# A change to a kernel

A Trainium2 kernel in raw Bass. Each change is traced through the code before it is run; then its result is given, and at the end why.

## The inputs

From the reference program:

~~~python
kernel_name = 'mk_gps_d1_gnn_r8_6fa1f9'
~~~

The reference program's inputs, by name, type and shape:

~~~text
x: float32 [6250, 512]
src: int32 [106250]
dst: int32 [106250]
edge_attr_64: float32 [106250, 64]
L0_gnn_u: float32 [1, 16]
L0_gnn_W1: float32 [576, 1024]
L0_gnn_b1: float32 [1024]
L0_gnn_W2: float32 [1024, 512]
L0_gnn_b2: float32 [512]
L0_mix_W_qkv: float32 [1536, 512]
L0_mix_b_qkv: float32 [1536]
L0_mix_W_out: float32 [512, 512]
L0_mix_b_out: float32 [512]
L0_ffn_Wg: float32 [512, 16]
L0_ffn_bg: float32 [16]
L0_ffn_We: float32 [16, 512, 512]
L0_ffn_be: float32 [16, 512]
~~~

## The kernel

This version passes the check below. Parts that the changes do not touch are left out, as marked.

~~~python
from contextlib import ExitStack
import concourse.bass as bass
from concourse import mybir
ALU = mybir.AluOpType
ACT = mybir.ActivationFunctionType
AX = mybir.AxisListType
F32 = mybir.dt.float32
F32R = mybir.dt.float32r
I32 = mybir.dt.int32
I16 = mybir.dt.int16
P = 128
TOKENS = 6250
DIM = 512
HEADS = 8
HDIM = DIM // HEADS
EDGES = 106250
EDIM = 64
HID = 1024
EXPERTS = 16
CH = DIM // P
QK = 2 * CH
JH = HID // P
BT = 512
FULL = TOKENS // BT
TAIL = TOKENS - FULL * BT
NB = FULL + 1
GT = P // HEADS
EPS = 1e-5
ROWS = 32
NG = FULL * CH + 1
MIX_PARTS = ((0, 8), (8, FULL * CH), (FULL * CH, NG))
TABLES = 5
TROWS = 6400
ECOLS = EDIM + 1
BATCH = 8
SLOTS = 4
LEAD = 3
WHOLE = EDGES // (BATCH * P)
LEFT = [((EDGES - WHOLE * BATCH * P) // P, P), (1, EDGES % P)]
NBATCH = WHOLE + len(LEFT)
def subtiles(n):
    return [min(P, n - s) for s in range(0, n, P)]
def over_blocks(eng, unroll, body):
    looped = (FULL - 1) // unroll
    with eng.Fori(0, looped) as i:
        for k in range(unroll):
            body(i * unroll + k, k, BT, BT)
    for b in range(looped * unroll, NB):
        sizes = [BT] * FULL + [TAIL, 0]
        body(b, b % unroll, sizes[b], sizes[b + 1])
def all_blocks(eng, unroll, body):
    sizes = [BT] * FULL + [TAIL, 0]
    for b in range(NB):
        body(b, b % unroll, sizes[b], sizes[b + 1])
def landed(b, k, unroll, dmas=1):
    return (b - k) * (16 * dmas // unroll) + 16 * dmas
def later_size(b, by):
    sizes = [BT] * FULL + [TAIL] + [0] * by
# ... lines 59 to 66 stand in the diff
class Share:
    def __init__(self, first, counts):
        self.first, self.counts = first, counts
        assert len(counts) == NB
        self.last = first + sum(counts)
    def batches(self, b):
        at = self.first + sum(self.counts[:b])
        return [(at + i, (at + i) % SLOTS) for i in range(self.counts[b])]
    def quads(self, b):
        return [(g, slot, q) for g, slot in self.batches(b) for q in range(len(quads_of(g)))]
def runs_of(sems):
    runs = []
    for n in sorted(sem.num for sem in sems):
        if runs and runs[-1].stop == n:
            runs[-1] = range(runs[-1].start, n + 1)
        else:
            runs.append(range(n, n + 1))
    return runs
def spread(work, slots):
    table = {}
    for i, item in enumerate(work):
        table.setdefault(i * slots // max(1, len(work)), []).append(item)
    return table
def shape_of(g):
    if isinstance(g, int) and g >= WHOLE:
        return LEFT[g - WHOLE]
    return BATCH, P
def quads_of(g):
# ... lines 95 to 101 stand in the diff
    def __init__(self, ctx, nc, c, p_sum):
        self.c, self.p_sum = c, p_sum
        def sb(what, shape, dt=F32):
            return [ctx.enter_context(nc.sbuf_tensor(f"edge_{what}{k}", shape, dt)) for k in range(SLOTS)]
        def sem(what):
            return ctx.enter_context(nc.semaphore(f"edge_{what}"))
        self.attr = sb("attr", [P, BATCH, ECOLS])
        self.dst = sb("dst", [P, BATCH], I32)
        self.dst_all = sb("dst_all", [P, BATCH * P], I16)
        self.dst_f = sb("dst_f", [P, BATCH])
        self.later = sb("later", [P, BATCH])
        self.row_a = sb("row_a", [P, BATCH])
        self.row_b = sb("row_b", [P, BATCH])
        self.row = sb("row", [P, BATCH], I32)
        self.sums = sb("sums", [P, BATCH, ECOLS])
        self.sel = [ctx.enter_context(nc.sbuf_tensor(f"edge_sel{k}", [P, 4, P], F32)) for k in range(2)]
        self.edges_in = [sem(f"edges_in{k}") for k in range(SLOTS)]
        self.ones_set = sem("ones_set")
        self.dst_step = sem("dst_step")
        self.dst_ready = sem("dst_ready")
        self.selected = sem("selected")
        self.summed = sem("summed")
        self.kept = sem("kept")
        self.row_step = sem("row_step")
        self.rows_ready = sem("rows_ready")
        self.sums_free = sem("sums_free")
        self.sems = self.edges_in + [self.ones_set, self.dst_step, self.dst_ready, self.selected, self.summed, self.kept,
                                     self.row_step, self.rows_ready, self.sums_free]
    def load(self, sp, g, k):
        if isinstance(g, int) and g >= NBATCH:
            return
        m, rows = shape_of(g)
        at = g * (BATCH * P) if not isinstance(g, int) else min(g, WHOLE) * BATCH * P + max(0, g - WHOLE) * LEFT[0][0] * P
        if not isinstance(g, int) or g >= SLOTS:
            sp.wait_ge(self.summed, 2 * g - 4)
            sp.sem_inc(self.c.passed, 1)
        sp.dma_start(self.dst[k][0:rows, 0:m],
                     self.c.dst[bass.ds(at, m * rows)].rearrange("(p m) -> p m", m=m)).then_inc(self.edges_in[k], 16)
        sp.dma_start(self.dst_all[k][0:rows, 0:m * rows],
                     self.c.dst16[bass.ds(at, m * rows)].unsqueeze(0).to_broadcast([rows, m * rows])
                     ).then_inc(self.edges_in[k], 16)
        sp.dma_start(self.attr[k][0:rows, 0:m, 0:EDIM],
                     self.c.edge_attr[bass.ds(at, m * rows), :].rearrange("(p m) d -> p m d", m=m)
                     ).then_inc(self.edges_in[k], 16)
    def load_ahead(self, sp, g, k):
        self.load(sp, g + LEAD, (k + LEAD) % SLOTS)
    def begin_sp(self, sp):
        sp.wait_ge(self.ones_set, SLOTS)
    def begin_dve(self, dve):
        for k in range(SLOTS):
            dve.memset(self.attr[k][:, :, EDIM:ECOLS], 1.0).then_inc(self.ones_set, 1)
        dve.sem_inc(self.summed, 2)
    def begin_act(self, act):
        act.sem_inc(self.kept, 2)
    def prepare(self, dve, g, k):
        m, rows = shape_of(g)
        dve.wait_ge(self.edges_in[k], (g - k) * (48 // SLOTS) + 48)
        dve.tensor_scalar(self.dst_f[k][0:rows, 0:m], self.dst[k][0:rows, 0:m], 0.0, None,
                          ALU.add).then_inc(self.dst_step, 1)
        dve.wait_ge(self.dst_step, g + 1)
        dve.tensor_scalar(self.row_a[k][0:rows, 0:m], self.dst_f[k][0:rows, 0:m], self.c.spare[0:rows, :],
                          None, ALU.subtract).then_inc(self.dst_ready, 1)
    def select(self, dve, g, k, q):
        m, rows = shape_of(g)
        if q == 0:
            self.prepare(dve, g, k)
        dve.wait_ge(self.summed, 2 * g + q + 1)
        j0, w = quads_of(g)[q]
        for j in range(w):
            t = j0 + j
            op = dve.scalar_tensor_tensor(
                out=self.sel[q][0:rows, j, 0:rows], in0=self.dst_all[k][0:rows, t:t + m * (rows - 1) + 1:m],
                scalar=self.dst_f[k][0:rows, t:t + 1], in1=self.c.upper[0:rows, 0:rows],
                op0=ALU.is_equal, op1=ALU.mult, accum_out=self.later[k][0:rows, t:t + 1])
        op.then_inc(self.selected, 1)
    def sum_tile(self, pe, g, k, q):
        rows = shape_of(g)[1]
        pe.wait_ge(self.selected, 2 * g + q + 1)
        pe.wait_ge(self.kept, 2 * g + q + 1)
        j0, w = quads_of(g)[q]
# ... lines 182 to 208 left out
    def begin_pool(self, pool):
        pool.sem_inc(self.sums_free, SLOTS - 1)
    def scatter(self, pool, g, k):
        m, rows = shape_of(g)
        for j in range(m):
            tile = g * BATCH + j if g <= WHOLE else WHOLE * BATCH + LEFT[0][0] + j
# ... lines 215 to 225 left out
            if j == TABLES - 1:
                pool.sem_inc(self.sums_free, 1)
    def landed_in(self, sp, t):
        sp.wait_ge(self.c.scattered[t], 16 * uses_of(t, WHOLE * BATCH + sum(m for m, rows in LEFT)))
    def scatter_all(self, pool):
        for g in range(NBATCH):
            self.scatter(pool, g, g % SLOTS)
class Weights:
# ... lines 234 to 239 left out
    def load(self, sp, first=0, last=None):
        for (src, raw, hi, lo), loaded in list(zip(self.items, self.loaded))[first:last]:
            sp.dma_start(raw, src).then_inc(loaded, 16)
# ... lines 243 to 260 left out
class Norm:
# ... lines 262 to 265 left out
        def sem(what):
            self.sems.append(sem_ctx.enter_context(nc.semaphore(f"{name}_{what}")))
            return self.sems[-1]
# ... lines 269 to 290 left out
    def load(self, sp, b, k, n):
        if n == BT:
            sp.dma_start(self.x[k][:, :, :], self.c.x[bass.ds(b * BT, n), :].rearrange("(s p) d -> p s d", p=P)
                         ).then_inc(self.x_in[k], 16)
        else:
            sp.dma_start(self.x[k][0:n, 0, :], self.c.x[bass.ds(b * BT, n), :]).then_inc(self.x_in[k], 16)
# ... lines 297 to 375 left out
        expert_i = ctx.enter_context(nc.sbuf_tensor("expert_i", [1, EXPERTS], I32))
        filled, shaped, converted, biases_in = [
            c.front.enter_context(nc.semaphore(name)) for name in ("filled", "shaped", "converted", "biases_in")]
        block = ctx.enter_context(nc.Block())
        @block.sync
        def _(sp):
            sp.dma_start(dst_i[:, 0:EACH], c.dst[0:P * EACH].rearrange("(p m) -> p m", p=P)).then_inc(biases_in, 16)
            sp.dma_start(dst_i[0:1, EACH:], c.dst[P * EACH:EDGES].rearrange("(a m) -> a m", a=1)).then_inc(biases_in, 16)
            sp.dma_start(c.bias_qk[:, :], c.b_qk).then_inc(biases_in, 16)
            sp.wait_ge(converted, 2)
            sp.dma_start(c.dst16[0:P * EACH].rearrange("(p m) -> p m", p=P), dst_h[:, 0:EACH]).then_inc(biases_in, 16)
            sp.dma_start(c.dst16[P * EACH:EDGES].rearrange("(a m) -> a m", a=1), dst_h[0:1, EACH:]).then_inc(biases_in, 16)
            sp.wait_ge(biases_in, 80)
        @block.gpsimd
        def _(pool):
            pool.memset(c.ident[:, :], 0.0)
            pool.memset(sel_f[:, :, :], 0.0)
            pool.memset(c.upper[:, :], 1.0).then_inc(filled, 1)
            pool.wait_ge(filled, 1)
            pool.affine_select(out=c.ident[:, :], in_=c.ident[:, :], compare_op=ALU.not_equal, fill=1.0, base=0,
                               pattern=[[-1, P]], channel_multiplier=1)
            for first in (0, CH):
                pool.affine_select(out=sel_f[:, :, :], in_=sel_f[:, :, :], compare_op=ALU.not_equal, fill=1.0,
                                   base=-first, pattern=[[-2, 2], [-2 * CH, CH], [-1, 2], [0, HDIM]],
                                   channel_multiplier=1).then_inc(filled, 1)
                pool.wait_ge(filled, 2 if first == 0 else 3)
            pool.affine_select(out=c.upper[:, :], in_=c.upper[:, :], compare_op=ALU.is_ge, fill=0.0, base=0,
                               pattern=[[1, P]], channel_multiplier=-1)
            pool.iota(spare_i[:, :], [[0, 1]], base=TOKENS, channel_multiplier=1)
            pool.iota(feat_i[:, :], [[P, CH]], base=0, channel_multiplier=1)
            pool.iota(expert_i[:, :], [[1, EXPERTS]], base=0, channel_multiplier=0).then_inc(shaped, 1)
        @block.vector
        def _(dve):
            dve.memset(c.gain[:, :], 0.0)
            dve.memset(c.shift[:, :], 0.0)
            dve.memset(c.eps[:, :], EPS)
            dve.memset(c.ones_row[:, :], 1.0)
            dve.wait_ge(biases_in, 48)
            dve.tensor_copy(dst_h[:, 0:EACH], dst_i[:, 0:EACH]).then_inc(converted, 1)
            dve.tensor_copy(dst_h[0:1, EACH:], dst_i[0:1, EACH:]).then_inc(converted, 1)
            dve.wait_ge(shaped, 1)
            dve.tensor_copy(c.sel[:, :, :], sel_f[:, :, :])
            dve.tensor_copy(c.spare[:, :], spare_i[:, :])
            dve.tensor_copy(c.feat[:, :], feat_i[:, :])
            dve.tensor_copy(c.expert_no[:, :], expert_i[:, :]).then_inc(converted, 1)
            dve.wait_ge(converted, 3)
def project_stage(nc, c, edges):
    me = Shared()
    share = Share(EARLY, SHARE_A)
    with ExitStack() as ctx:
        def sb(what, shape, dt=F32):
            return ctx.enter_context(nc.sbuf_tensor(f"pr_{what}", shape, dt))
        def bank(what):
            return ctx.enter_context(nc.psum_tensor(f"pr_{what}", [P, BT], F32))
        def sem(what):
            return c.front.enter_context(nc.semaphore(f"pr_{what}"))
        W3 = 3 * DIM
        RING = 4
        PAIR = 2 * BT
        w_hi = sb("w_hi", [P, CH, W3], F32R)
        w_lo = sb("w_lo", [P, CH, W3], F32R)
        w1_hi = sb("w1_hi", [P, CH, HID], F32R)
        w1_lo = sb("w1_lo", [P, CH, HID], F32R)
        zero = sb("zero", [P, TROWS // P * ECOLS // 5])
        bias_v = sb("bias_v", [P, DIM])
        stage = sb("stage", [P, RING * PAIR + CH * DIM])
        pair = [stage[:, i * PAIR:(i + 1) * PAIR].rearrange("p (o t) -> p o t", o=2) for i in range(RING)]
        v = stage[:, RING * PAIR:RING * PAIR + CH * DIM].rearrange("p (s d) -> p s d", s=CH)
        part = [sb(f"part{k}", [P, QK]) for k in range(2)]
        turn_banks = [bank(f"turn{k}") for k in range(2)]
        v_bank = [bank(f"v_bank{k}") for k in range(2)]
        out_bank = [bank(f"out_bank{k}") for k in range(2)]
        norm = Norm(ctx, c.front, nc, c, "pr_norm", turn_banks)
        weights = Weights(c.front, nc, "pr_w", [
            (c.w_qkv[i * P:(i + 2) * P, :].rearrange("(o p) f -> p o f", p=P),
             stage[:, i * W3:(i + 2) * W3].rearrange("p (o f) -> p o f", o=2), w_hi[:, i:i + 2, :], w_lo[:, i:i + 2, :])
            for i in (0, 2)] + [
            (c.w1[i * P:(i + 2) * P, :].rearrange("(o p) f -> p o f", p=P),
             norm.early[:, i * HID:(i + 2) * HID].rearrange("p (o f) -> p o f", o=2), w1_hi[:, i:i + 2, :],
             w1_lo[:, i:i + 2, :]) for i in (0, 2)])
# ... lines 456 to 466 stand in the diff
                     ).then_inc(tables_zero[ZERO_AT[t]], 16)
    def groups(n):
        return ([("v", s) for s in range(len(subtiles(n)))] + [("qk", o) for o in range(QK)]
                + [("h", j) for j in range(JH)])
    def quad_at(b, k):
        return spread(share.quads(b), 20 if b < FULL else 17)
    def next_quads(b, k, g, places):
        if g + 1 < places:
            return quad_at(b, k).get(g + 1, [])
        return quad_at(b + 1, 1 - k).get(0, []) if b + 1 < NB else []
    def sp_program(sp):
        norm.load(sp, 0, 0, BT)
        sp.sem_inc(v_stored, 16)
        for i in range(RING):
            sp.sem_inc(out_stored[i], 16)
        edges.begin_sp(sp)
        edges.load(sp, 0, 0)
# ... lines 484 to 494 stand in the diff
        zero_table(sp, 4)
        edges.load(sp, 3, 3)
        def body(b, k, n, after):
            batches = spread(share.batches(b), 4)
            for i in range(4):
                for batch in batches.get(i, []):
                    edges.load_ahead(sp, *batch)
                if i == 0 and later_size(b, 2):
                    sp.wait_ge(norm.xn_ready, b * CH + CH)
                    sp.sem_inc(c.passed, 1)
                    norm.load(sp, b + 2, k, later_size(b, 2))
                if i == 0:
                    sp.wait_ge(v_bank_free, b * CH + (2 + len(subtiles(n))))
                    sp.sem_inc(c.passed, 1)
                    if n == BT:
                        sp.dma_start(c.v[cols(b, n), :].rearrange("(s p) d -> p s d", p=P), v[:, :, :]
                                     ).then_inc(v_stored, 16)
                    else:
                        sp.dma_start(c.v[cols(b, n), :], v[0:n, 0, :]).then_inc(v_stored, 16)
                for p in (2 * i, 2 * i + 1):
                    kept, row = (c.qk, 2 * p * P) if p < CH else (c.h_pre, 2 * (p - CH) * P)
                    sp.wait_ge(out_free, b * OUTS + (2 * p + 2 + 2))
                    sp.sem_inc(c.passed, 1)
                    sp.dma_start(kept[row:row + 2 * P, cols(b, n)].rearrange("(o p) t -> p o t", p=P),
                                 pair[p % RING][:, :, 0:n]).then_inc(out_stored[p % RING], 16)
        all_blocks(sp, 2, body)
    def pe_program(pe):
        pe.sem_inc(out_mm, 1)
        for g in range(EARLY):
            for q in range(2):
                edges.sum_tile(pe, g, g, q)
        for s in range(CH):
            norm.turn(pe, 0, BT, s, s - 1 if s >= 2 else None)
        weights.wait(pe, 2)
        def body(b, k, n, after):
            pe.wait_ge(norm.split[0], b * CH + len(subtiles(n)))
            quads = quad_at(b, k)
            for g, (kind, i) in enumerate(groups(n)):
                if kind == "v":
                    r = subtiles(n)[i]
                    pe.wait_ge(v_bank_free, b * CH + i + 1)
                    products(pe, v_bank[i % 2][0:r, :], norm.pairs(k, slice(i * P, i * P + r)),
                             [(w_hi[:, ch, 2 * DIM:W3], w_lo[:, ch, 2 * DIM:W3]) for ch in range(CH)]
                             ).then_inc(v_mm, 1)
                else:
                    e = i if kind == "qk" else QK + i
                    hi, lo = (w_hi, w_lo) if kind == "qk" else (w1_hi, w1_lo)
                    if e == QK:
                        weights.wait(pe, 4)
                    pe.wait_ge(out_free, b * OUTS + e + 1)
                    cut = slice(i * P, (i + 1) * P)
                    products(pe, out_bank[e % 2][:, 0:n], [(hi[:, ch, cut], lo[:, ch, cut]) for ch in range(CH)],
                             norm.pairs(k, slice(0, n))).then_inc(out_mm, 1)
                for quad in quads.get(g, []):
                    edges.sum_tile(pe, *quad)
                if after and 7 <= g < 7 + len(subtiles(after)):
                    norm.turn(pe, b + 1, after, g - 7, b * CH + (CH + g - 7 - 1))
        all_blocks(pe, 2, body)
    def act_program(act):
        edges.begin_act(act)
        for g in range(EARLY):
            for q in range(2):
                edges.keep(act, g, g, q)
        norm.deviation(act, 0, BT)
        for s in range(CH):
            norm.split_hi(act, 0, 0, BT, s)
        weights.split_hi(act, 0, 2)
        act.sem_inc(out_free, 2)
        def body(b, k, n, after):
            quads = quad_at(b, k)
            for g, (kind, i) in enumerate(groups(n)):
                if kind != "v":
                    e = i if kind == "qk" else QK + i
                    p = e // 2
                    act.wait_ge(out_mm, b * OUTS + e + 2)
                    if e % 2 == 0:
                        act.wait_ge(out_stored[p % RING], b * (16 * OUTS // 2 // RING) + (16 * (p // RING) + 16))
                    if kind == "qk":
                        if e == 0:
                            act.wait_ge(added, b)
                        act.activation(pair[p % RING][:, e % 2, 0:n], out_bank[e % 2][:, 0:n], ACT.Sigmoid,
                                       bias=c.bias_qk[:, i:i + 1], accum_out=part[k][:, i:i + 1]).then_inc(out_free, 1)
                    else:
                        act.activation(pair[p % RING][:, e % 2, 0:n], out_bank[e % 2][:, 0:n], ACT.Copy
                                       ).then_inc(out_free, 1)
# ... lines 580 to 591 left out
    def dve_program(dve):
        edges.begin_dve(dve)
        dve.memset(zero[:, :], 0.0).then_inc(edges.ones_set, 1)
        for g in range(EARLY):
# ... lines 596 to 601 left out
        dve.memset(c.sums[:, :], 0.0).then_inc(added, 1)
        weights.split_lo(dve, 0, 2)
        dve.wait_ge(bias_v_in, 16)
        def body(b, k, n, after):
            quads = quad_at(b, k)
            for g, (kind, i) in enumerate(groups(n)):
# ... lines 608 to 633 left out
                if kind == "h" and i == 4:
                    dve.wait_ge(out_free, b * OUTS + (2 + QK))
                    dve.wait_ge(added, b + 1)
                    dve.tensor_tensor(c.sums[:, :], c.sums[:, :], part[k][:, :], ALU.add).then_inc(added, 1)
# ... lines 638 to 640 left out
    def over(eng):
# ... lines 642 to 644 left out
        eng.wait_ge(added, NB + 1)
    def zeroed(pool, t):
        pool.wait_ge(tables_zero[ZERO_AT[t]], 16 * ZERO_AT.count(ZERO_AT[t]))
    me.sp, me.pe, me.act, me.dve, me.over, me.zeroed, me.last = (
        sp_program, pe_program, act_program, dve_program, over, zeroed, share.last)
# ... lines 650 to 673 left out
def norms_stage(nc, c, edges, before):
# ... lines 675 to 677 left out
    with ExitStack() as ctx:
# ... lines 679 to 682 left out
        def sem(what):
            return c.front.enter_context(nc.semaphore(f"nm_{what}"))
# ... lines 685 to 697 left out
        wide_mm, taken, added = sem("wide_mm"), sem("taken"), sem("added")
        me.sems = q_in + k_in + [built, io_mm, io_kept, turned, inverted, r_hi_ready, r_split, r_turned, r_ready,
                                 wide_mm, taken, added]
    def sp_program(sp):
        before.over(sp)
        def load(b):
            if b >= U:
                sp.wait_ge(taken, (b - U) * QK + CH)
            sp.dma_start(q[b % U][:, :, 0:sizes[b]], c.qk[0:DIM, block_at(b)].rearrange("(o p) t -> p o t", p=P)
                         ).then_inc(q_in[b % U], 16)
            if b >= U:
                sp.wait_ge(k_in[b % U], b // U * 16)
            sp.dma_start(kept_block(c, b), c.qk[DIM:2 * DIM, block_at(b)].rearrange("(o p) t -> p o t", p=P)
                         ).then_inc(k_in[b % U], 16)
        for b in range(U):
            load(b)
        for b in range(NB):
            for batch in share.batches(b):
                edges.load_ahead(sp, *batch)
            if b + U < NB:
                load(b + U)
# ... lines 719 to 801 left out
    def dve_program(dve):
# ... lines 803 to 805 left out
        dve.memset(c.shares[:, :], 0.0).then_inc(added, 1)
        def invert(b):
# ... lines 808 to 811 left out
            if b == NB - 1:
                dve.wait_ge(added, 1)
# ... lines 814 to 821 left out
        for b in range(NB):
# ... lines 823 to 837 left out
            dve.wait_ge(added, b + 1)
            dve.tensor_tensor(c.shares[:, :], c.shares[:, :], part[b % 2][:, :], ALU.add).then_inc(added, 1)
    def over(eng):
        eng.wait_ge(added, NB + 1)
    me.sp, me.pe, me.act, me.dve, me.over, me.last = sp_program, pe_program, act_program, dve_program, over, share.last
    return me
def scale_stage(nc, c, edges, before):
# ... lines 845 to 852 left out
        def sem(what):
            return c.front.enter_context(nc.semaphore(f"sc_{what}"))
# ... lines 855 to 876 left out
    def sp_program(sp):
        before.over(sp)
        def load(b):
            if b >= U:
                sp.wait_ge(io_mm, b - U + 1)
            sp.dma_start(q[b % U][:, :, 0:sizes[b]], c.qk[0:DIM, block_at(b)].rearrange("(o p) t -> p o t", p=P)
                         ).then_inc(q_in[b % U], 16)
        for b in range(U):
            load(b)
        for b in range(NB):
            for batch in share.batches(b):
                edges.load_ahead(sp, *batch)
            if b + U < NB:
                load(b + U)
# ... lines 891 to 981 left out
    me.sp, me.pe, me.act, me.dve, me.over, me.last = sp_program, pe_program, act_program, dve_program, over, share.last
    return me
def attend_stage(nc, c, edges, before):
# ... lines 985 to 993 left out
        def sem(what):
            return c.whole.enter_context(nc.semaphore(f"at_{what}"))
# ... lines 996 to 1053 left out
    def sp_program(sp):
# ... lines 1055 to 1079 left out
        weights.load(sp)
# ... lines 1081 to 1367 left out
    me.sp, me.pe, me.act, me.dve, me.over, me.last = sp_program, pe_program, act_program, dve_program, over, share.last
# ... lines 1369 to 1371 left out
        edges = Edges(ctx, nc, c, [ctx.enter_context(nc.psum_tensor(f"edge_sum{q}", [P, BT], F32)) for q in range(2)])
# ... lines 1373 to 1385 left out
def gnn_stage(nc, c, edges, before):
    me = Shared()
    with ExitStack() as ctx:
# ... lines 1389 to 1392 left out
        def sem(what):
            return c.whole.enter_context(nc.semaphore(f"gn_{what}"))
# ... lines 1395 to 1399 left out
        agg_raw = sb("agg_raw", [P, TABLES, CH, ECOLS])
# ... lines 1401 to 1446 left out
    def preload(sp):
        sp.wait_ge(before.mixed, FULL * before.STEPS)
        weights.load(sp)
    def sp_program(sp):
# ... lines 1451 to 1459 left out
        def load_tables(b, n):
            for t in range(TABLES):
# ... lines 1462 to 1468 left out
        for t in range(TABLES):
# ... lines 1470 to 1606 left out
    def dve_program(dve):
        def add_tables(b, n):
            r, ns = subtiles(n)[-1], len(subtiles(n))
            dve.wait_ge(table_in, b * (16 * TABLES) + 16 * TABLES)
# ... lines 1611 to 1741 left out
    me.sp, me.pe, me.act, me.dve, me.pool, me.preload = (
        sp_program, pe_program, act_program, dve_program, pool_program, preload)
# ... lines 1744 to 1752 left out
        def sem(what):
            return c.whole.enter_context(nc.semaphore(f"ex_{what}"))
# ... lines 1755 to 1932 left out
    me.sp, me.pe, me.act, me.dve, me.pool = sp_program, pe_program, act_program, dve_program, pool_program
    return me
def kernel_body(nc, c):
    with ExitStack() as ctx, ExitStack() as c.whole:
        def sb(what, shape, dt=F32):
            return ctx.enter_context(nc.sbuf_tensor(what, shape, dt))
        c.scattered = [ctx.enter_context(nc.semaphore(f"scattered{t}")) for t in range(TABLES)]
# ... lines 1940 to 2014 left out
def build(nc, shapes):
# ... lines 2016 to 2031 left out
    c.table = [nc.dram_tensor(f"table{t}", [TROWS, ECOLS], F32, kind="Internal").ap() for t in range(TABLES)]
# ... lines 2033 to 2042 left out
~~~

## The check

Each version is built for the chip and then run in the instruction-level simulator with its race detector on. The run must end, and the outputs must be finite and agree with the reference within bounds. A version can fail by a data race, a semaphore race, a deadlock, NaN or inf, wrong values, a read of memory that it has not written, or a refusal by the build. The simulator fills memory that was never written with NaN and refuses most reads of bytes that still belong to an earlier tile. The race detector takes semaphore waits and drains, with what follows from them, as order. Queue order serves between TensorE's matmuls and transposes, except in the row-tile case below; on another engine it does not order a compute instruction's write after an earlier compute instruction's read, whatever the distance. It also counts as data races, when nothing orders them, two engines on one PSUM bank and 32-partition quadrant, reads included; two matmuls from different row tiles of one tiling mode into one bank and quadrant; and two Pool instructions in which different Q7 cores both read or both write the same 16 partitions, the cores being counted from each operand's start partition. A wait on an engine's compute instruction covers its earlier compute instructions. Most reads of SBUF or PSUM bytes last written under another tensor's name are refused, padding included.

## Change 1, to the kernel above

~~~diff
--- before.py
+++ after.py
@@ -59,8 +59,8 @@
     return sizes[b + by] if isinstance(b, int) else BT
 def cols(b, n):
     return bass.ds(b * BT, n)
-EARLY = 1
-SHARE_A = [5, 4, 5, 4, 5, 5, 4, 5, 5, 4, 5, 3, 0]
+EARLY = 2
+SHARE_A = [4, 4, 5, 4, 5, 5, 4, 5, 5, 4, 5, 3, 0]
 SHARE_B = [1, 1, 1, 1, 1, 1, 1, 1, 1, 1, 1, 1, 0]
 SHARE_C = [1, 0, 0, 1, 0, 0, 1, 0, 0, 1, 0, 0, 0]
 SHARE_D = [3, 3, 3, 3, 3, 3, 3, 3, 3, 3, 3, 1, 0]
@@ -95,7 +95,7 @@
     m = shape_of(g)[0]
     return [(j, min(4, m - j)) for j in range(0, m, 4)]
 def table_of(tile):
-    return tile % (2 if tile < BATCH else 3 if tile < 2 * BATCH else TABLES)
+    return tile % (3 if tile < 2 * BATCH else TABLES)
 def uses_of(t, last):
     return sum(table_of(tile) == t for tile in range(last))
 class Edges:
@@ -456,11 +456,11 @@
         v_mm, v_bank_free, v_stored = sem("v_mm"), sem("v_bank_free"), sem("v_stored")
         out_mm, out_free = sem("out_mm"), sem("out_free")
         out_stored = [sem(f"out_stored{i}") for i in range(RING)]
-        added, tables_zero = sem("added"), [sem(f"tables_zero{i}") for i in range(3)]
+        added, tables_zero = sem("added"), [sem(f"tables_zero{i}") for i in range(2)]
         bias_v_in = sem("bias_v_in")
         me.sems = norm.sems + weights.sems + [v_mm, v_bank_free, v_stored, out_mm, out_free, added, bias_v_in] + tables_zero + out_stored
     OUTS = QK + JH
-    ZERO_AT = (0, 0, 1, 2, 2)
+    ZERO_AT = (0, 0, 0, 1, 1)
     def zero_table(sp, t):
         sp.dma_start(c.table[t].rearrange("(p b a) c -> p b (a c)", p=P, b=5),
                      zero[:, :].unsqueeze(1).to_broadcast([P, 5, TROWS // P * ECOLS // 5])
@@ -484,11 +484,11 @@
         sp.wait_ge(edges.ones_set, SLOTS + 1)
         zero_table(sp, 0)
         zero_table(sp, 1)
+        zero_table(sp, 2)
+        edges.load(sp, 1, 1)
         weights.load(sp, 0, 2)
         norm.load(sp, 1, 1, BT)
-        edges.load(sp, 1, 1)
         sp.dma_start(bias_v[:, :], c.b_v.partition_broadcast(P)).then_inc(bias_v_in, 16)
-        zero_table(sp, 2)
         edges.load(sp, 2, 2)
         weights.load(sp, 2, 4)
         zero_table(sp, 3)
~~~

### Trace

1. Hunks in order.
 - Hunk 1: `EARLY` 1→2 and `SHARE_A[0]` 5→4. This touches the batch numbers of the project stage, the slots `g % SLOTS`, `edges_in`, `summed`, `selected`, `kept`.
 - Hunk 2: `table_of` gives tiles 0..15 modulo 3, so batch 0 now also uses table 2.
 - Hunk 3: `tables_zero` shrinks from 3 semaphores to 2, and `ZERO_AT` becomes (0, 0, 0, 1, 1).
 - Hunk 4: SP order. `zero_table(sp, 2)` and `edges.load(sp, 1, 1)` move earlier.

2. Does the batch total still hold? The old list sums to 54, the new one to 53. `Share.last` is 1+54 = 55 before and 2+53 = 55 after. `SHARE_B` adds 12, `SHARE_C` 4, `SHARE_D` 34, giving 105. `WHOLE` is 106250 // 1024 = 103, and two leftover batches make `NBATCH` 105. Every batch is still computed once, and the later stages start at the same number.

3. Zeroing of tables. `zero_table` adds 16 to `tables_zero[ZERO_AT[t]]`; index 0 gets three DMAs (48), index 1 two (32). `zeroed` waits for `16 * ZERO_AT.count(ZERO_AT[t])`, which is 48 and 32. The full sum is required, so no partial count of mixed DMAs can satisfy it. The source `zero` is written by a DVE memset that brings `ones_set` to 5, and SP waits for `SLOTS + 1` = 5 first. Where Pool calls `zeroed` is left out, so nothing is concluded about that call.

4. Table choice. `uses_of` counts through the same `table_of`, so the expected totals in `landed_in` follow the change. The per-tile waits of `scatter` are in omitted lines and are not judged.

5. Early work. PE runs `sum_tile` for g = 0, 1 with slots 0, 1, and ACT runs `keep` for the same pairs. `edges.load(sp, 0, 0)` and `edges.load(sp, 1, 1)` precede the weights on SP, and g < SLOTS skips the `summed` wait. `prepare` for g = 1, k = 1 waits for `(1 - 1) * 12 + 48` = 48 on `edges_in[1]`, which the three DMAs of load 1 supply. The two early batches get their data.

6. Which batches does SP load? The whole preamble is printed: loads 0, 1, 2 and finally `edges.load(sp, 3, 3)`. In the body, `edges.load_ahead(sp, *batch)` loads `g + LEAD` = g + 3. Is the sequence gapless? Before the change, block 0 began with g = 1, whose look-ahead is 4. After it, `share.batches(0)` is g = 2, 3, 4, 5, spread one to each i. The loads are therefore 5 (slot 1), 6 (slot 2), 7 (slot 3), 8 (slot 0). Batch 4 is loaded by nothing: `load_ahead` would need g = 1, which is now an early batch.

7. What does the consumer of batch 4 do? Batch 4 has slot 0. `prepare` waits on `edges_in[0]` for `(4 - 0) * 12 + 48` = 96. Load 0 contributed 48. The next contribution to that semaphore is load 8, at i = 3 of block 0.

8. Can load 8 run first and release it, giving wrong data rather than a stall? `load` waits `summed >= 2*8 - 4` = 12. `begin_dve` puts 2 there, and the counting of `select` (`2 * g + q + 1`) implies one per quad, so 12 means ten quads, batches 0 to 4. The lines that increment `summed` are left out, but the protocol of two per batch is fixed by the printed waits. Load 8 needs batch 4 finished, and batch 4 needs load 8.

9. Earlier trips reach this point. Load 5 needs 6, batches 0 and 1; load 6 needs 8, batch 2; load 7 needs 10, batch 3. All these have data from the preamble. Slot counts match too: load 5 brings `edges_in[1]` to 96, as `prepare(5)` wants.

10. Spread of the stall. DVE blocks in `prepare` on batch 4, so `selected` stays short of `2 * 4 + 1`. PE blocks in `sum_tile`, since batch 4 lies among block 0's quads at `quad_at(0, 0)`. SP blocks at load 8. No printed path to the missing 48 increments remains.

11. Weighing. The zero-table regrouping and the batch totals close; omitted scatter lines leave a small doubt about an earlier race. The missing load of batch 4 is certain on every schedule, because the look-ahead starts one batch too late for two early batches with four preloaded slots. The forecast is a hang in block 0 of the project stage, with DVE waiting on `edges_in[0]` for 96 and SP waiting on `summed` for 12.

Verdict before the run: it deadlocks (chance of passing: 3 in 100).

### Result

The version deadlocked.

~~~text
DeadlockException: Deadlock detected!
simulate(): machine quiescent with 14 timeline(s) still parked — deadlock:
  Core 0: DVE waits for SP, SP waits for ACT, ACT waits for PE, PE waits for DVE.
  Core 0: DVE is stuck at I-14454 (TensorScalarPtr, kernel.py:159): edge_edges_in0 (Sem112) is 48 and must be >= 96. SP I-184 (DMACopy, kernel.py:138) would add 16, but comes 11 instructions after I-169, where SP is stuck; 74 more instructions would add to it.
  Core 0: SP is stuck at I-169 (EventSemaphore, just before kernel.py:518): pr_out_free (Sem
~~~

## Trying a fix

Steps 6 and 7 found this: `edge_edges_in0` stays at 48 against 96 because `EARLY = 2` leaves batch 4 unloaded. I-184 belongs to load 8; SP stops sooner, before kernel.py:518, on `pr_out_free`, where the message is cut. The preamble must supply early batch 1's look-ahead.

~~~diff
--- before.py
+++ after.py
@@ -495,4 +495,6 @@
         zero_table(sp, 4)
         edges.load(sp, 3, 3)
+        for g in range(1, EARLY):
+            edges.load_ahead(sp, g, g)
         def body(b, k, n, after):
             batches = spread(share.batches(b), 4)
~~~

The added call loads batch 4 into slot 0 after `summed` reaches 4, when batch 0 is finished, and brings `edges_in[0]` to 96. That wait needs only early work whose data SP has already issued. Loads 5 to 8 follow unchanged, and the `passed` total again covers batches 4 to 104. The remaining risk is in the left-out lines: the Pool calls of `zeroed` and the table waits of `scatter`, which the hang may have hidden. A pass is likely. Chance of passing: 87 in 100.

The patched version passed the check.

The run confirms that batch 4 now gets its data and that block 0 goes on; the patched version was not run on a chip. The patch cures the fault and gives up no part of the change. "The preamble must supply" is too strict: the load could also stand in block 0 before the `out_free` wait of p = 3. The forecast's doubt about `zeroed` and `scatter` concerned left-out lines, and the check found no fault there.

## Why change 1 failed

Before the change, block 0 began at g = 1, whose look-ahead with `LEAD = 3` is batch 4, so preamble and loop met without a gap.

SP stops before load 8 for this reason. Eight quads over 20 places put batch 4's first quad at place 10, right after the product e = 6. PE waits there, likely on `selected`, so ACT can raise `out_free` to 2 + 7 = 9 at most. SP needs 2 * 3 + 4 = 10 for p = 3, which closes the ring.

The rule comes from the code: the increments that a wait needs must not themselves depend on what comes after that wait. By the code the only increments of `edges_in[0]` still to come, from load 8 on, stand behind SP waits that need batch 4, so a chip would hang too (not run).

The trace in hindsight. Steps 6 and 7 decided it, and both hold.

Step 10 is false in "SP blocks at load 8", and step 11 in "SP waiting on `summed` for 12". SP is stuck on `pr_out_free`, by the arithmetic at p = 3. Step 9's "Earlier trips reach this point" is false for load 7: SP stops at i = 1, before it, so only loads 5 and 6 are issued. Load 8's own cycle in step 8 is sound but not the one met.

Step 8 rested on left-out `summed` increments. Step 3 left Pool's calls of `zeroed` open and step 4 the waits of `scatter`; the patched version keeps the new tables and semaphores and passes, so that doubt is settled for the check.

To carry over. When the number of items handled before a look-ahead loop, the look-ahead distance or the number of preloaded items changes, list the items the preamble and the loop's first look-ahead load, and check that none falls between them.
